# A change to a kernel

A Trainium2 kernel in raw Bass. Each change is traced through the code before it is run; then its result is given, and at the end why.

## The inputs

From the reference program:

~~~python
kernel_name = 'mk_decoder_postln_d1_seqx_r4_4b40fe'
~~~

The reference program's inputs, by name, type and shape:

~~~text
x: float32 [4, 1024, 256]
ctx_1024: float32 [4, 64, 256]
L0_attn_Wq: float32 [256, 256]
L0_attn_bq: float32 [256]
L0_attn_Wk: float32 [256, 256]
L0_attn_bk: float32 [256]
L0_attn_Wv: float32 [256, 256]
L0_attn_bv: float32 [256]
L0_attn_Wo: float32 [256, 256]
L0_attn_bo: float32 [256]
L0_xattn_Wq: float32 [256, 256]
L0_xattn_bq: float32 [256]
L0_xattn_Wkv: float32 [512, 256]
L0_xattn_bkv: float32 [512]
L0_xattn_Wo: float32 [256, 256]
L0_xattn_bo: float32 [256]
L0_ffn_ln1_w: float32 [256]
L0_ffn_ln1_b: float32 [256]
L0_ffn_w_qkv: float32 [256, 768]
L0_ffn_w_proj: float32 [256, 256]
L0_ffn_ln2_w: float32 [256]
L0_ffn_ln2_b: float32 [256]
L0_ffn_gate_w: float32 [256, 8]
L0_ffn_gate_b: float32 [8]
L0_ffn_w1: float32 [8, 256, 1024]
L0_ffn_w2: float32 [8, 1024, 256]
~~~

## The kernel

This version passes the check below. Parts that the changes do not touch are left out, as marked.

~~~python
from contextlib import ExitStack
import numpy as np
import concourse.bass as bass
from concourse import mybir
F32 = mybir.dt.float32
BF16 = mybir.dt.bfloat16
I32 = mybir.dt.int32
U32 = mybir.dt.uint32
ALU = mybir.AluOpType
ACT = mybir.ActivationFunctionType
AX = mybir.AxisListType
ds = bass.ds
B, S, D, H = 4, 1024, 256, 16
DK = D // H
P = 128
TPB = S // P
NT = B * TPB
# ... lines 18 to 23 left out
class Chain:
    def __init__(self, eng, sem, base=0):
        self.eng, self.sem, self.base, self.n = eng, sem, base, 0
    def link(self, ins):
        self.n += 1
        ins.then_inc(self.sem, 1)
        self.eng.wait_ge(self.sem, self.base + self.n)
def autocorrelation(nc, ctx, t, dram):
    def sb(name, shape, dt=F32):
        return ctx.enter_context(nc.sbuf_tensor("sb_" + name, shape, dt))
    def sem(name):
        return ctx.enter_context(nc.semaphore(name))
    X, ps = t["X"], t["ps"]
# ... lines 37 to 81 left out
    fold_steps, cross_steps, corr_steps, dve_steps, sort_steps = (sem("a_" + n) for n in (
# ... lines 83 to 85 left out
    with nc.Block() as block:
# ... lines 87 to 120 left out
        def _(pe):
# ... lines 122 to 134 left out
            def batch(b, last):
                pe.wait_ge(spectrum_T, 6 * (b + 1))
                for f in range(8):
                    r, q = f // 4, f % 4
                    if f < 4 and f % 2 == 0:
                        pe.wait_ge(corr_done, 2 + KT * b - 1 + f // 2)
                    elif f >= 4:
                        pe.wait_ge(qk_copied, 8 * b + f - 3)
                    for k in range(KT):
                        mm = pe.matmul(ps[4 + f % 4][:, :], xfT[:, k, r, q * P:(q + 1) * P], w_qk[:, k, :],
                                       start=(k == 0), stop=(k == KT - 1 and f != 3))
                    if f == 3:
                        mm = pe.matmul(ps[7][:, :], f0[:, :], b_qk[:, :], start=False, stop=True)
                    mm.then_inc(qk_done, 1)
                if not last:
                    forward(b + 1)
                pe.wait_ge(cross_done, b + 2)
                for c in range(KT):
                    cs = slice(c * P, (c + 1) * P)
                    for n, f in enumerate((0, 1, 4, 5)):
                        pe.matmul(ps[4 + 2 * c][:, :], cross[:, f, cs], inv_odd[:, n, :], start=(n == 0), stop=(n == 3))
                    for h in range(2):
                        for n in range(2):
                            mm = pe.matmul(ps[5 + 2 * c][:, h * 256:(h + 1) * 256], cross[:, 2 + h + 4 * n, cs],
                                           inv_even[:, 2 * h + n, :], start=(n == 0), stop=(n == 1))
                    mm.then_inc(inv_done, 1)
# ... lines 161 to 204 left out
        def _(act):
# ... lines 206 to 215 left out
            def batch(b, last):
                act.wait_ge(cross_done, b + 1)
                for f in range(8):
                    act.wait_ge(qk_done, 8 * b + f + 1)
                    act.activation(qk[:, f, :], ps[4 + f % 4][:, :], ACT.Identity).then_inc(qk_copied, 1)
                if not last:
                    turned(b + 1)
# ... lines 223 to 245 left out
        def _(dve):
# ... lines 247 to 255 left out
            def batch(b, last):
                if not last:
                    dve.wait_ge(spectrum, 4 * (b + 1))
                    folding(b + 1)
                dve.wait_ge(qk_copied, 8 * (b + 1))
                ch = Chain(dve, cross_steps, 4 * b)
                qr, kr, qi, ki = qk[:, 0:4, 0:D], qk[:, 0:4, D:2 * D], qk[:, 4:8, 0:D], qk[:, 4:8, D:2 * D]
                dve.tensor_tensor(cross[:, 4:8, :], qi, kr, ALU.mult)
                ch.link(dve.tensor_tensor(prod[:, :, :], qr, ki, ALU.mult))
                ch.link(dve.tensor_tensor(cross[:, 4:8, :], cross[:, 4:8, :], prod[:, :, :], ALU.subtract))
                dve.tensor_tensor(cross[:, 0:4, :], qr, kr, ALU.mult)
                ch.link(dve.tensor_tensor(prod[:, :, :], qi, ki, ALU.mult))
                ch.link(dve.tensor_tensor(cross[:, 0:4, :], cross[:, 0:4, :], prod[:, :, :], ALU.add))
                dve.tensor_copy(cross[0:1, 7, :], prod[0:1, 3, :])
                dve.tensor_tensor(cross[0:1, 3, :], qk[0:1, 3, 0:D], qk[0:1, 3, D:2 * D],
                                  ALU.mult).then_inc(cross_done, 1)
                ch = Chain(dve, corr_steps, 2 * KT * b)
                for c in range(KT):
                    dve.wait_ge(inv_done, KT * b + c + 1)
                    ch.link(dve.tensor_copy(prod[:, c, :], ps[5 + 2 * c][:, 256:512]))
                    dve.tensor_tensor(uv[:, c, 0, :], ps[5 + 2 * c][:, 0:256], prod[:, c, :], ALU.add)
                    ch.link(dve.tensor_tensor(uv[:, c, 1, :], prod[:, c, :], ps[5 + 2 * c][:, 0:256], ALU.subtract))
                    odd = ps[4 + 2 * c][:, :].rearrange("p (r n) -> p r n", r=2)
                    row = corr[:, ds(b * KT + c, 1), :].rearrange("p o (a r n) -> p (o a) r n", a=2, r=2)
                    dve.tensor_tensor(row[:, 0], uv[:, c, :, :], odd, ALU.add)
                    dve.tensor_tensor(row[:, 1], uv[:, c, :, :], odd, ALU.subtract).then_inc(corr_done, 1)
# ... lines 282 to 285 left out
            with dve.Fori(0, B - 1) as b:
                batch(b, False)
            batch(B - 1, True)
            ch = Chain(dve, dve_steps)
            dve.wait_ge(corr_done, 2 + G)
            for g in range(G):
                last = dve.max(m8[:, g, :], corr[:, g, :])
            ch.link(last)
            ch.link(dve.tensor_tensor(d8[:, :, :], m8[:, :, :], m8[:, :, 0:1].broadcast_to([P, G, TOP]), ALU.subtract))
            dve.sem_inc(diffs, 1)
            ch.link(dve.tensor_reduce(tail[:, 0:1], d8[:, :, TOP - 1], AX.X, ALU.max))
            dve.tensor_scalar(tail[:, 1:2], tail[:, 0:1], EXP_ZERO, None, ALU.is_ge).then_inc(tail_local, 1)
            dve.wait_ge(v_in, 80)
            for c in range(KT):
                dve.wait_ge(v_copied, c + 1)
                dve.tensor_tensor(
                    vblk[:, c, :, :].rearrange("p b (h i) -> p b h i", h=8),
                    vT[:, c, :].rearrange("p (b i) -> p b i", b=B).unsqueeze(2).broadcast_to([P, B, 8, DK]),
                    head_mask[:, :].unsqueeze(1).unsqueeze(3).broadcast_to([P, B, 8, DK]), ALU.mult).then_inc(vblk_done, 1)
# ... lines 305 to 307 left out
            ch.link(dve.tensor_reduce(wsum[:, :], e8[:, :, :], AX.X, ALU.add))
            ch.link(dve.reciprocal(wrec[:, :], wsum[:, :]))
            dve.wait_ge(zeroed, 2)
            ch.link(dve.tensor_tensor(w_sort[:, :, 0:TOP], e8[:, :, :],
                                      wrec[:, :].unsqueeze(2).broadcast_to([P, G, TOP]), ALU.mult))
# ... lines 313 to 315 left out
            with dve.If(general > 0):
                gs = Chain(dve, sort_steps)
                gs.link(dve.tensor_scalar(neg_m[:, :], m8[:, :, 0], -1.0, None, ALU.mult))
                STEPS = S // TOP
                for g in range(G):
                    with dve.Fori(0, STEPS) as i:
                        st = Chain(dve, sort_steps, 1 + g * STEPS * 2 + i * 2)
                        st.link(dve.max(cur8[:, :], corr[:, g, :]))
                        dve.tensor_copy(w_sort[:, g, ds(i * TOP, TOP)], cur8[:, :])
                        st.link(dve.match_replace(corr[:, g, :], cur8[:, :], corr[:, g, :], LOWEST))
                    dve.sem_inc(sorted_done, 1)
                for g in range(G):
                    dve.wait_ge(gen_exps, g + 1)
                    gs2 = Chain(dve, sort_steps, 1 + G * STEPS * 2 + g)
                    gs2.link(dve.reciprocal(wrec[:, g:g + 1], wsum[:, g:g + 1]))
                    dve.tensor_scalar(w_sort[:, g, :], w_sort[:, g, :], wrec[:, g:g + 1], None,
                                      ALU.mult).then_inc(gen_weights, 1)
                for b in range(B):
                    for i in range(1, TPB):
                        n = b * (TPB - 1) + i - 1
                        dve.wait_ge(gen_y, n + 1)
                        dve.tensor_tensor(X[:, b * TPB + i, :], X[:, b * TPB + i, :], ps[n % 4][:, 0:D],
                                          ALU.add).then_inc(gen_added, 1)
                dve.wait_ge(gen_added, B * (TPB - 1))
                dve.nop()
            dve.sem_inc(weights, 1)
            for b in range(B):
                dve.wait_ge(y_done, b + 1)
# ... lines 344 to 356 stand in the diff
def cross_attention(nc, ctx, t, dram):
    def sb(name, shape, dt=F32):
        return ctx.enter_context(nc.sbuf_tensor("sb_b_" + name, shape, dt))
    def sem(name):
        return ctx.enter_context(nc.semaphore("b_" + name))
    X, ps, pz, ident, neg_half = t["X"], t["ps"], t["pz"], t["ident"], t["neg_half"]
    C = dram["ctxT"].shape[1] // B
    HP = H // 2
# ... lines 365 to 375 left out
    ones_row = sb("ones_row", [1, P])
# ... lines 377 to 379 left out
    stats = sb("stats", [P, TPB, 6])
    mv = sb("mv", [P, TPB, 2])
    rstd = sb("rstd", [P, TPB])
    xs = sb("xs", [P, TPB, D])
# ... lines 384 to 391 left out
    w_in = sem("w_in")
    zeroed, k_done, k_copied, v_done = sem("zeroed"), sem("k_done"), sem("k_copied"), sem("v_done")
    kblk_done, vblk_done = sem("kblk_done"), sem("vblk_done")
    dve_steps = sem("dve_steps")
    spare = t["spare"]
    var_done, rstd_done, xs_done, xT_done, xT_copied, q_done, q_copied = (sem(n) for n in (
        "var_done", "rstd_done", "xs_done", "xT_done", "xT_copied", "q_done", "q_copied"))
    scores, shifted, probs, probsT, probsT_copied, pv, y_done, yT_done, yT_copied, out_done, res_done = (
        sem(n) for n in ("scores", "shifted", "probs", "probsT", "probsT_copied", "pv", "y_done", "yT_done",
                         "yT_copied", "out_done", "res_done"))
    loads = [
# ... lines 403 to 413 left out
    with nc.Block() as block:
        @block.sync
        def _(sp):
            for dst, src in loads:
                sp.dma_start(dst, src).then_inc(w_in, 16)
# ... lines 419 to 504 left out
        def _(act):
# ... lines 506 to 516 left out
            with act.Fori(0, B) as b:
# ... lines 518 to 526 left out
                for s in range(TPB + 2):
# ... lines 528 to 540 left out
                    if s < TPB:
                        act.wait_ge(shifted, n0 + s + 1)
                        act.activation(pr[:, s % 2, :, :], pr[:, s % 2, :, :], ACT.Exp,
                                       scale=float(DK) ** -0.5).then_inc(probs, 1)
        @block.vector
        def _(dve):
# ... lines 547 to 555 left out
            LINKS = 3 + 2 * TPB
            with dve.Fori(0, B) as b:
                n0 = b * TPB
                ch = Chain(dve, dve_steps, b * LINKS)
                tiles = X[:, ds(n0, TPB), :]
# ... lines 561 to 563 left out
                for n in range(TPB):
                    tp = dve.tensor_scalar(xs[:, n, :], tiles[:, n, :], mv[:, n, 0:1], rstd[:, n:n + 1],
                                           ALU.subtract, ALU.mult)
                tp.then_inc(xs_done, 1)
                for s in range(TPB + 2):
                    u, v = s - 1, s - 2
                    if s < TPB:
# ... lines 571 to 575 left out
                        dve.tensor_tensor(pr[:, s % 2, :, :], sc,
                                          mx[:, s % 2, :].unsqueeze(2).broadcast_to([P, H, C]), ALU.subtract).then_inc(shifted, 1)
                    if 0 <= u < TPB:
                        dve.wait_ge(pv, n0 + u + 1)
                        o = ps[6][:, 0:H * (DK + 1)].rearrange("p (h d) -> p h d", h=H)
                        ch.link(dve.reciprocal(rec[:, u % 2, :], o[:, :, DK]))
                        if u >= 2:
                            dve.wait_ge(yT_done, n0 + u - 1)
                        dve.tensor_tensor(y[:, u % 2, :].rearrange("p (h d) -> p h d", h=H), o[:, :, 0:DK],
                                          rec[:, u % 2, :].unsqueeze(2).broadcast_to([P, H, DK]), ALU.mult).then_inc(y_done, 1)
                    if 0 <= v < TPB:
                        dve.wait_ge(out_done, n0 + v + 1)
                        dve.tensor_tensor(tiles[:, v, :], xs[:, v, :], ps[7][:, D:2 * D], ALU.add).then_inc(res_done, 1)
                dve.wait_ge(res_done, 1 + n0 + TPB)
            assert ch.n == LINKS, ch.n
def project_qkv(nc, ctx, t, dram):
    def sb(name, shape, dt=F32):
        return ctx.enter_context(nc.sbuf_tensor("sb_c_" + name, shape, dt))
    def sem(name):
        return ctx.enter_context(nc.semaphore("c_" + name))
    X, ps, pz, ident, neg_half, v_all = t["X"], t["ps"], t["pz"], t["ident"], t["neg_half"], t["v_all"]
# ... lines 597 to 599 left out
    stats = sb("stats", [P, TPB, 6])
    mv = sb("mv", [P, TPB, 2])
    rstd = sb("rstd", [P, TPB])
    xs = sb("xs", [P, TPB, D])
    xT = sb("xT", [P, KT, S])
    parts = sb("parts", [P, 2, 3, S], BF16)
    rest = sb("rest", [P, 2, S])
    w_in, dve_steps = sem("w_in"), sem("dve_steps")
    spare = t["spare"]
    var_done, rstd_done, xs_done, xT_done, xT_copied = (sem(n) for n in (
        "var_done", "rstd_done", "xs_done", "xT_done", "xT_copied"))
    qk_done, high_done, rest_done, mid_done, low_done = (sem(n) for n in (
        "qk_done", "high_done", "rest_done", "mid_done", "low_done"))
    stored = [sem("stored0"), sem("stored1")]
    v_done, v_copied = sem("v_done"), sem("v_copied")
    U = 2 * KT
    loads = [(w[:, :, :], dram["w_qkv"].rearrange("(k p) n -> p k n", p=P)),
             (ln_w[:, :], dram["ln1_w"]), (ln_b[:, :], dram["ln1_b"])]
    with nc.Block() as block:
        @block.sync
        def _(sp):
            for q in stored:
                sp.sem_inc(q, 16)
            for dst, src in loads:
                sp.dma_start(dst, src).then_inc(w_in, 16)
            with sp.Fori(0, B) as b:
                for u in range(U):
                    dst = (dram["q_parts"], dram["k_parts"])[u // KT]
                    sp.wait_ge(high_done, U * b + u + 1)
                    sp.wait_ge(mid_done, U * b + u + 1)
                    sp.wait_ge(low_done, U * b + u + 1)
                    for i in range(3):
                        sp.dma_start(dst[i, ds(b * D + (u % KT) * P, P), :], parts[:, u % 2, i, :]).then_inc(stored[u % 2], 16)
            for q in stored:
# ... lines 634 to 651 stand in the diff
            with pe.Fori(0, B) as b:
                pe.wait_ge(xs_done, 2 * (b + 1))
                pe.wait_ge(v_copied, 1 + TPB // 2 * b)
                for n in range(TPB):
                    for k in range(KT):
                        tr = pe.transpose(ps[2 * (n // 4) + k][:, n % 4 * P:(n % 4 + 1) * P],
                                          xs[:, n, k * P:(k + 1) * P], ident[:, :])
                    if n % 4 == 3:
                        tr.then_inc(xT_done, 1)
                pe.wait_ge(xT_copied, 4 * (b + 1))
                for u in range(U):
                    if u >= 2:
                        pe.wait_ge(rest_done, 1 + U * b + u - 1)
                    else:
                        pe.wait_ge(rest_done, 1 + U * b)
# ... lines 667 to 670 left out
                    mm.then_inc(qk_done, 1)
                for n in range(TPB // 2):
                    for r in range(2):
                        i = 2 * n + r
                        for k in range(KT):
                            mm = pe.matmul(ps[n][:, r * D:(r + 1) * D], xT[:, k, i * P:(i + 1) * P],
                                           w[:, k, 2 * D:3 * D], start=(k == 0), stop=(k == KT - 1))
                    mm.then_inc(v_done, 1)
        @block.scalar
# ... lines 680 to 685 stand in the diff
                    for k in range(KT):
                        act.activation(xT[:, k, h * 512:(h + 1) * 512], ps[2 * h + k][:, :], ACT.Identity,
                                       bias=ln_b[:, k:k + 1], scale=ln_w[:, k:k + 1]).then_inc(xT_copied, 1)
                for u in range(U):
                    act.wait_ge(qk_done, U * b + u + 1)
# ... lines 691 to 696 stand in the diff
                                   ps[n][:, :].rearrange("p (r h d) -> p h r d", r=2, h=H), ACT.Identity).then_inc(v_copied, 1)
# ... lines 698 to 716 stand in the diff
                        dve.wait_ge(low_done, U * b + u - 1)
                    dve.scalar_tensor_tensor(out=rest[:, u % 2, :],
# ... lines 719 to 726 stand in the diff
    def sem(name):
        return ctx.enter_context(nc.semaphore("m_" + name))
    ps, ident, v_all, y_all = t["ps"], t["ident"], t["v_all"], t["y_all"]
    HEADS = B * H
    R = 6 * DK
    NB = 4
    q_s = sb("q", [R + 3, NB, S], BF16)
    k_s = sb("k", [R + 3, NB, S], BF16)
    v_s = sb("v", [P, 2, TPB, 32])
    pT = sb("pT", [P, 4, S])
    mx2 = sb("mx2", [P, 2, TPB, 2])
    neg_mx = sb("neg_mx", [P, 2, TPB])
    mxT = sb("mxT", [TPB, P])
    mx_rest = sb("mx_rest", [TPB, P])
    mx_parts = sb("mx_parts", [TPB, 2, 3, P], BF16)
    y_raw = sb("y_raw", [P, 256])
    rec = sb("rec", [P, 8])
    q_in = [sem(f"qk_in{i}") for i in range(NB)]
    max_in = [sem(f"max_in{i}") for i in range(NB)]
# ... lines 746 to 753 stand in the diff
            body(s, s, s // NB, 0)
        with eng.Fori(1, HEADS // NB) as it:
            for q in range(NB):
                body(it * NB + q, q, it, None)
        for s in range(HEADS, HEADS + 3):
            body(s, s % NB, s // NB, HEADS)
    def has(s, lag, edge):
        return edge is None or 0 <= s - lag < HEADS
    def turn(par, it, lag):
        return (par - lag) % NB, it + 1 - (1 if par < lag else 0)
    with nc.Block() as block:
        @block.sync
        def _(sp):
            def load(g, i):
                for dst, src, rows in ((q_s, "q_parts", ((0, 3), (0, 2), (0, 1))), (k_s, "k_parts", (0, 1, 2))):
                    at = 0
                    for n, r in zip((3, 2, 1), rows):
                        for j in range(n):
                            part = (r[0] + j) if src == "q_parts" else r
                            sp.dma_start(dst[at:at + DK, i, :], dram[src][part, ds(g * DK, DK), :]).then_inc(q_in[i], 16)
                            at += DK
            load(0, 0)
            def slot(s, par, it, edge):
                if has(s, -1, edge):
                    if not (edge == 0 and s + 1 < NB):
                        sp.wait_ge(scores2, 2 * TPB * (s + 2 - NB))
                    load(s + 1, (par + 1) % NB)
                if has(s, 1, edge):
                    i, _ = turn(par, it, 1)
                    sp.wait_ge(split_done, s)
                    for r in range(3):
                        sp.dma_start(q_s[R + r:R + r + 1, i, :].rearrange("o (t n) -> o t n", t=TPB),
                                     mx_parts[:, (par - 1) % 2, r, :]).then_inc(max_in[i], 16)
            for s in range(NB):
                slot(s, s, 0, 0)
            with sp.Fori(1, HEADS // NB - 1) as it:
                for q in range(NB):
                    slot(it * NB + q, q, it, None)
# ... lines 792 to 794 left out
        def _(pool):
            pool.memset(v_s[:, :, :, DK + 1:32], 0.0).then_inc(set_up, 1)
            pool.memset(v_s[:, :, :, DK:DK + 1], 1.0).then_inc(set_up, 1)
            pool.wait_ge(set_up, 3)
            def slot(s, par, it, edge):
                if has(s, 2, edge):
                    if not (edge == 0 and s - 4 < 0):
                        pool.wait_ge(pv, TPB * (s - 3))
# ... lines 803 to 808 stand in the diff
            pe.wait_ge(set_up, 3)
            def free_bank(read, g, par, j, edge):
                n = 2 * TPB * par + j
                if n == 0:
                    need = 2 * TPB * g
                elif n < 3:
                    need = 0
                else:
                    need = 2 * TPB * g + j - 2
                if not isinstance(need, int) or need > 0:
                    pe.wait_ge(read, need)
                return n % 3
            def sums(e, par2, m, edge_first):
                if m == 0 and not edge_first:
                    pe.wait_ge(y_copied, e)
                pe.wait_ge(exped, 2 * TPB * e + 2 * (m + 1))
# ... lines 825 to 828 left out
                mm.then_inc(pv, 1)
            def slot(s, par, it, edge):
                one, two, three = has(s, 0, edge), has(s, 2, edge), has(s, 3, edge)
                if one:
                    i, use = turn(par, it, 0)
                    pe.wait_ge(q_in[i], 12 * 16 * use)
                if two:
                    i2, use2 = turn(par, it, 2)
                for k in range(TPB):
                    if one:
                        for h in range(2):
                            j = 2 * k + h
                            bank = free_bank(maxed, s, par, j, edge)
                            pe.matmul(ps[bank][:, :], q_s[0:R, i, k * P:(k + 1) * P],
                                      k_s[0:R, i, h * 512:(h + 1) * 512], start=True, stop=True).then_inc(scores1, 1)
                    if two:
                        e = s - 2
                        if k == 0:
                            pe.wait_ge(max_in[i2], 48 * use2)
                            pe.wait_ge(v_in, e + 1)
                        for h in range(2):
                            j = 2 * k + h
                            bank = 3 + free_bank(exped, e, par, j, edge)
                            mm = pe.matmul(ps[bank][:, :], k_s[:, i2, k * P:(k + 1) * P],
                                           q_s[:, i2, h * 512:(h + 1) * 512], start=True, stop=True)
                            mm.then_inc(scores2, 1)
                    if k < 2:
                        if three:
                            sums(s - 3, (par - 3) % 2, TPB - 2 + k, False)
                    elif two:
                        sums(s - 2, par % 2, k - 2, edge == 0 and s == 2)
                    if k == 1 and has(s, 1, edge):
                        pe.wait_ge(neg_done, s)
                        if not (edge == 0 and s < 4):
                            pe.wait_ge(y_stored, s - 3)
                        pe.transpose(ps[7][0:TPB, 0:P], neg_mx[:, (par - 1) % 2, :], ident[:, :]).then_inc(mxT_done, 1)
                    if k == 4 and three:
                        pe.wait_ge(y_copied, s - 2)
                        if has(s, 1, edge):
                            pe.wait_ge(mxT_read, s)
                        else:
                            pe.wait_ge(y_stored, s - 3)
                        for r in range(2):
                            tr = pe.transpose(ps[7][:, r * P:(r + 1) * P], y_raw[:, r * P:(r + 1) * P], ident[:, :])
                        tr.then_inc(yT_done, 1)
            slots(pe, slot)
        @block.scalar
        def _(act):
            def slot(s, par, it, edge):
                two, three = has(s, 2, edge), has(s, 3, edge)
                for k in range(TPB):
                    if two:
                        e = s - 2
                        for h in range(2):
                            j = 2 * k + h
                            act.wait_ge(scores2, 2 * TPB * e + j + 1)
                            if h == 0 and not (edge == 0 and s == 2 and k < 4):
# ... lines 886 to 891 stand in the diff
                            act.wait_ge(yT_done, s - 3)
                        act.activation(y_raw[:, :], ps[6][:, 0:256], ACT.Identity).then_inc(y_copied, 1)
            slots(act, slot)
        @block.vector
        def _(dve):
# ... lines 897 to 934 stand in the diff
        return ctx.enter_context(nc.sbuf_tensor("sb_g_" + name, shape, dt))
    def sem(name):
        return ctx.enter_context(nc.semaphore("g_" + name))
    X, Z, ps, pz, ident, neg_half, y_all, logits = (t[n] for n in (
        "X", "Z", "ps", "pz", "ident", "neg_half", "y_all", "logits"))
    E = dram["gate_w"].shape[1]
    w = sb("w", [P, KT, D])
    w_gate = sb("w_gate", [P, KT, E])
    b_gate = sb("b_gate", [1, E])
    ln_w = sb("ln_w", [P, KT])
    ln_b = sb("ln_b", [P, KT])
    ones_row = sb("ones_row", [1, P])
    zeros = sb("zeros", [P, D])
    stats = sb("stats", [P, TPB, 6])
    mv = sb("mv", [P, TPB, 2])
    rstd = sb("rstd", [P, TPB])
# ... lines 951 to 953 left out
    zs = sb("zs", [P, TPB, D])
    zT = sb("zT", [P, KT, S])
    w_in, dve_steps, ready, cleared = sem("w_in"), sem("dve_steps"), sem("ready"), sem("cleared")
    ys_done, yT_done, yT_copied, out_done, res_done = (sem(n) for n in (
        "ys_done", "yT_done", "yT_copied", "out_done", "res_done"))
    spare, x3_added = t["spare"], sem("x3_added")
    var_done, rstd_done, zs_done, z_kept, zT_done, zT_copied, logits_done, logits_copied = (sem(n) for n in (
        "var_done", "rstd_done", "zs_done", "z_kept", "zT_done", "zT_copied", "logits_done", "logits_copied"))
    loads = [(w[:, :, :], dram["w_proj"].rearrange("(k p) n -> p k n", p=P)),
             (w_gate[:, :, :], dram["gate_w"].rearrange("(k p) n -> p k n", p=P)),
             (b_gate[:, :], dram["gate_b"]), (ln_w[:, :], dram["ln2_w"]), (ln_b[:, :], dram["ln2_b"])]
    with nc.Block() as block:
        @block.sync
        def _(sp):
            for dst, src in loads:
                sp.dma_start(dst, src).then_inc(w_in, 16)
            sp.wait_ge(ready, 2)
            sp.dma_start(dram["sorted"].rearrange("(j p) d -> p j d", p=P),
                         zeros[:, :].unsqueeze(1).broadcast_to([P, dram["sorted"].shape[0] // P, D])).then_inc(cleared, 16)
# ... lines 973 to 1000 stand in the diff
                                          ys[:, n, k * P:(k + 1) * P], ident[:, :])
# ... lines 1002 to 1014 stand in the diff
                        tr = pe.transpose(ps[2 * (n // 4) + k][:, n % 4 * P:(n % 4 + 1) * P],
                                          zs[:, n, k * P:(k + 1) * P], ident[:, :])
                    if n % 4 == 3:
# ... lines 1018 to 1066 stand in the diff
    def sem(name):
        return ctx.enter_context(nc.semaphore("r_" + name))
    ps, logits, dest, owner, Z = (t[n] for n in ("ps", "logits", "dest", "owner", "Z"))
    E = dram["gate_w"].shape[1]
    J = dram["sorted"].shape[0] // P
    before = sb("before", [P, P])
    every = sb("every", [P, P])
    prefer = sb("prefer", [P, E])
    starts = sb("starts", [P, NT])
# ... lines 1076 to 1090 left out
    w_in, ones_set, hot_done, counted, steps, dest_done, scattered = (sem(n) for n in (
        "w_in", "ones_set", "hot_done", "counted", "steps", "dest_done", "scattered"))
    loads = [(before[:, :], dram["before"]), (prefer[:, :], dram["prefer"]), (starts[:, :], dram["starts"]),
             (block_no[:, :], dram["block_no"])]
    with nc.Block() as block:
        @block.sync
        def _(sp):
            for dst, src in loads:
                sp.dma_start(dst, src).then_inc(w_in, 16)
        @block.gpsimd
        def _(pool):
            pool.memset(every[:, :], 1.0).then_inc(ones_set, 1)
            pool.wait_ge(dest_done, 1)
            for n in range(NT):
                pool.indirect_dma_start(dram["sorted"], bass.IndirectOffsetOnAxis(ap=dest[:, n:n + 1], axis=0),
                                        Z[:, n, :], None).then_inc(scattered, 16)
            pool.wait_ge(scattered, 16 * NT)
        @block.tensor
        def _(pe):
            pe.wait_ge(w_in, 16 * len(loads))
# ... lines 1111 to 1116 left out
        def _(dve):
            dve.wait_ge(w_in, 16 * len(loads))
            ch = Chain(dve, steps)
            def over_e(ap):
                return ap.unsqueeze(2).broadcast_to([P, NT, E])
            ch.link(dve.tensor_reduce(best[:, :], logits[:, :, :], AX.X, ALU.max))
            ch.link(dve.tensor_tensor(hot[:, :, :], logits[:, :, :], over_e(best[:, :]), ALU.is_equal))
# ... lines 1124 to 1153 left out
def experts(nc, ctx, t, dram):
    def sb(name, shape, dt=F32):
        return ctx.enter_context(nc.sbuf_tensor("sb_e_" + name, shape, dt))
    def sem(name):
        return ctx.enter_context(nc.semaphore("e_" + name))
    ps, pz, ident, owner = (t[n] for n in ("ps", "pz", "ident", "owner"))
    E, _, HID = dram["w1"].shape
    HT = HID // P
    J = dram["sorted"].shape[0] // P
    W = 3
# ... lines 1164 to 1175 left out
    stored = [sem(f"stored{i}") for i in range(W)]
    xT_done, xT_copied, h_done, h_copied, y_done, y_copied = (sem(n) for n in (
# ... lines 1178 to 1180 left out
    with nc.Block() as block:
# ... lines 1182 to 1212 left out
        def _(pe):
            def turn(j, it, q):
                pe.wait_ge(rows_in[q], 16 * (it + 1))
                pe.wait_ge(xT_copied, 2 * j)
                for k in range(KT):
                    tr = pe.transpose(ps[7][:, k * P:(k + 1) * P], x_in[:, q, k * P:(k + 1) * P], ident[:, :])
                tr.then_inc(xT_done, 1)
# ... lines 1220 to 1286 left out
def finish(nc, ctx, t, dram, out):
    def sb(name, shape, dt=F32):
        return ctx.enter_context(nc.sbuf_tensor("sb_f_" + name, shape, dt))
    def sem(name):
        return ctx.enter_context(nc.semaphore("f_" + name))
    X, dest, Y, neg_half = (t[n] for n in ("X", "dest", "Z", "neg_half"))
    stats = sb("stats", [P, TPB, 6])
    mv = sb("mv", [P, TPB, 2])
    rstd = sb("rstd", [P, TPB])
    gathered = [sem(f"gathered{b}") for b in range(B)]
    spare = t["spare"]
    summed, dve_steps, var_done, rstd_done, normed, stored = (sem(n) for n in (
        "summed", "dve_steps", "var_done", "rstd_done", "normed", "stored"))
    with nc.Block() as block:
# ... lines 1301 to 1312 left out
        def _(dve):
            ch = Chain(dve, dve_steps)
            for b in range(B):
                dve.wait_ge(gathered[b], 16 * TPB)
                tiles = X[:, b * TPB:(b + 1) * TPB, :]
# ... lines 1318 to 1321 left out
                for n in range(TPB):
                    tp = dve.tensor_scalar(tiles[:, n, :], tiles[:, n, :], mv[:, n, 0:1], rstd[:, n:n + 1],
# ... lines 1324 to 1331 left out
def decoder(nc, dram, out):
    E = dram["gate_w"].shape[1]
# ... lines 1334 to 1338 left out
    with ExitStack() as ctx:
        def sb(name, shape, dt=F32):
            return ctx.enter_context(nc.sbuf_tensor(name, shape, dt))
        t = {}
        pz = ctx.enter_context(nc.psum_tensor("banks", [P, 8, 512], F32))
        t["pz"], t["ps"] = pz, [pz[:, i, :] for i in range(8)]
        t["X"] = sb("X", [P, NT, D])
        t["ident"] = sb("ident_sb", [P, P])
        t["neg_half"] = sb("neg_half", [P, TPB])
        t["spare"] = ctx.enter_context(nc.semaphore("spare"))
# ... lines 1349 to 1360 left out
        with ExitStack() as attention:
            t["y_all"] = attention.enter_context(nc.sbuf_tensor("y_all", [P, B * H, TPB, DK], F32))
            with ExitStack() as own:
                t["v_all"] = own.enter_context(nc.sbuf_tensor("v_all", [P, B * H, TPB, DK], F32))
# ... lines 1365 to 1368 left out
            t["Z"] = attention.enter_context(nc.sbuf_tensor("Z", [P, NT, D], F32))
            t["logits"] = attention.enter_context(nc.sbuf_tensor("logits", [P, NT, E], F32))
            t["dest"] = attention.enter_context(nc.sbuf_tensor("dest", [P, NT], U32))
            t["owner"] = attention.enter_context(nc.sbuf_tensor("owner", [1, J], I32))
# ... lines 1373 to 1395 left out
def kernel(**inputs):
# ... lines 1397 to 1403 left out
    E = f["L0_ffn_gate_w"].shape[1]
# ... lines 1405 to 1442 left out
~~~

## The check

Each version is built for the chip and then run in the instruction-level simulator with its race detector on. The run must end, and the outputs must be finite and agree with the reference within bounds. A version can fail by a data race, a semaphore race, a deadlock, NaN or inf, wrong values, a read of memory that it has not written, or a refusal by the build. The simulator fills memory that was never written with NaN and refuses most reads of bytes that still belong to an earlier tile.

## Change 1, to the kernel above

~~~diff
--- before.py
+++ after.py
@@ -344,13 +344,13 @@
                 dve.tensor_tensor(X[:, b * TPB, :], X[:, b * TPB, :], ps[4 + b][:, 0:D], ALU.add)
 def alone(eng, spare):
     eng.sem_inc(spare, 1)
-def layer_stats(dve, ch, tiles, stats, mv, spare):
+def layer_stats(dve, ch, tiles, stats, mv, spare, count=TPB):
     alone(dve, spare)
-    for n in range(TPB):
+    for n in range(count):
         last = dve.bn_stats(stats[:, n, :], tiles[:, n, :])
     ch.link(last)
     alone(dve, spare)
-    for n in range(TPB):
+    for n in range(count):
         last = dve.bn_aggr(mv[:, n, :], stats[:, n, :])
     ch.link(last)
     ch.link(dve.tensor_scalar(mv[:, :, 1], mv[:, :, 1], EPS, None, ALU.add))
@@ -634,18 +634,21 @@
                 sp.wait_ge(q, 16 + 3 * 16 * B * U // 2)
         @block.gpsimd
         def _(pool):
-            with pool.Fori(0, B) as b:
-                for r in range(2):
-                    pool.wait_ge(var_done, 2 * b + r + 1)
-                    pool.tensor_tensor(rstd[:, :], mv[:, :, 1], neg_half[:, :], ALU.pow).then_inc(rstd_done, 1)
+            def scale(b, r):
+                pool.wait_ge(var_done, 2 * b + r + 1)
+                pool.tensor_tensor(rstd[:, :], mv[:, :, 1], neg_half[:, :], ALU.pow).then_inc(rstd_done, 1)
+            def units(b, last):
                 for u in range(U):
-                    pool.wait_ge(rest_done, 1 + U * b + u + 1)
-                    pool.wait_ge(stored[u % 2], 16 + 48 * (U // 2 * b + u // 2))
-                    alone(pool, spare)
-                    pool.tensor_copy(parts[:, u % 2, 1, :], rest[:, u % 2, :]).then_inc(mid_done, 1)
+                    if u % 2 == 0 and not last:
+                        scale(b + 1, u // 2)
                     pool.wait_ge(mid_done, U * b + u + 1)
                     pool.tensor_tensor(parts[:, u % 2, 2, :], rest[:, u % 2, :], parts[:, u % 2, 1, :],
                                        ALU.subtract).then_inc(low_done, 1)
+            scale(0, 0)
+            scale(0, 1)
+            with pool.Fori(0, B - 1) as b:
+                units(b, False)
+            units(B - 1, True)
         @block.tensor
         def _(pe):
             pe.wait_ge(w_in, 16 * len(loads))
@@ -680,6 +683,9 @@
         def _(act):
             act.sem_inc(v_copied, 1)
             act.wait_ge(w_in, 16 * len(loads))
+            def middle(b, u):
+                act.wait_ge(rest_done, 1 + U * b + u + 1)
+                act.activation(parts[:, u % 2, 1, :], rest[:, u % 2, :], ACT.Identity).then_inc(mid_done, 1)
             with act.Fori(0, B) as b:
                 for h in range(2):
                     act.wait_ge(xT_done, 2 * b + h + 1)
@@ -691,6 +697,9 @@
                     act.wait_ge(stored[u % 2], 16 + 48 * (U // 2 * b + u // 2))
                     act.activation(parts[:, u % 2, 0, :], pz[:, 4 + 2 * (u % 2):6 + 2 * (u % 2), :].rearrange("p q n -> p (q n)"),
                                    ACT.Identity, scale=float(DK) ** -0.5 if u < KT else 1.0).then_inc(high_done, 1)
+                    if u >= 1:
+                        middle(b, u - 1)
+                middle(b, U - 1)
                 for n in range(TPB // 2):
                     act.wait_ge(v_done, TPB // 2 * b + n + 1)
                     act.activation(v_all[:, ds(b * H, H), 2 * n:2 * n + 2, :],
@@ -698,19 +707,18 @@
         @block.vector
         def _(dve):
             dve.sem_inc(rest_done, 1)
-            LINKS = 6
-            with dve.Fori(0, B) as b:
-                ch = Chain(dve, dve_steps, b * LINKS)
+            def norm(b, r):
+                ch = Chain(dve, dve_steps, 6 * b + 3 * r)
                 tiles = X[:, ds(b * TPB, TPB), :]
-                for r in range(2):
-                    layer_stats(dve, ch, tiles, stats, mv, spare)
-                    dve.sem_inc(var_done, 1)
-                    dve.wait_ge(rstd_done, 2 * b + r + 1)
-                    for n in range(TPB):
-                        tp = dve.tensor_scalar((tiles, xs)[r][:, n, :], tiles[:, n, :], mv[:, n, 0:1], rstd[:, n:n + 1],
-                                               ALU.subtract, ALU.mult)
-                    tp.then_inc(xs_done, 1)
-                    dve.wait_ge(xs_done, 2 * b + r + 1)
+                layer_stats(dve, ch, tiles, stats, mv, spare)
+                dve.sem_inc(var_done, 1)
+                dve.wait_ge(rstd_done, 2 * b + r + 1)
+                for n in range(TPB):
+                    tp = dve.tensor_scalar((tiles, xs)[r][:, n, :], tiles[:, n, :], mv[:, n, 0:1], rstd[:, n:n + 1],
+                                           ALU.subtract, ALU.mult)
+                tp.then_inc(xs_done, 1)
+                dve.wait_ge(xs_done, 2 * b + r + 1)
+            def units(b, last):
                 for u in range(U):
                     dve.wait_ge(high_done, U * b + u + 1)
                     if u >= 2:
@@ -719,8 +727,14 @@
                                              in0=pz[:, 4 + 2 * (u % 2):6 + 2 * (u % 2), :].rearrange("p q n -> p (q n)"),
                                              scalar=float(DK) ** -0.5 if u < KT else 1.0, in1=parts[:, u % 2, 0, :],
                                              op0=ALU.mult, op1=ALU.subtract).then_inc(rest_done, 1)
+                    if u % 2 == 0 and not last:
+                        norm(b + 1, u // 2)
                 dve.wait_ge(low_done, U * (b + 1))
-            assert ch.n == LINKS, ch.n
+            norm(0, 0)
+            norm(0, 1)
+            with dve.Fori(0, B - 1) as b:
+                units(b, False)
+            units(B - 1, True)
 def self_attention(nc, ctx, t, dram):
     def sb(name, shape, dt=F32):
         return ctx.enter_context(nc.sbuf_tensor("sb_m_" + name, shape, dt))
@@ -746,8 +760,8 @@
     set_up, v_in, scores1, maxed, neg_done, mxT_done, mxT_read, split_done = (sem(n) for n in (
         "set_up", "v_in", "scores1", "maxed", "neg_done", "mxT_done", "mxT_read", "split_done"))
     y_rec, spare = sem("y_rec"), t["spare"]
-    scores2, exped, pv, y_copied, yT_done, y_stored, dve_steps = (sem(n) for n in (
-        "scores2", "exped", "pv", "y_copied", "yT_done", "y_stored", "dve_steps"))
+    scores2, exped, pv, y_copied, yT_done, y_stored, pool_steps = (sem(n) for n in (
+        "scores2", "exped", "pv", "y_copied", "yT_done", "y_stored", "pool_steps"))
     LINKS1 = 3
     def slots(eng, body):
         for s in range(NB):
@@ -803,6 +817,19 @@
                     alone(pool, spare)
                     pool.tensor_copy(v_s[:, par % 2, :, 0:DK],
                                      v_all[:, ds(s - 2, 1), :, :].rearrange("p o n d -> p (o n) d")).then_inc(v_in, 1)
+                if has(s, 1, edge):
+                    c = Chain(pool, pool_steps, (s - 1) * LINKS1)
+                    mp = mx_parts[:, (par - 1) % 2, :, :]
+                    i, use = turn(par, it, 3)
+                    if not (edge == 0 and s < 3):
+                        pool.wait_ge(max_in[i], 48 * use)
+                    pool.wait_ge(mxT_read, s)
+                    alone(pool, spare)
+                    c.link(pool.tensor_copy(mp[:, 0, :], mxT[:, :]))
+                    c.link(pool.tensor_tensor(mx_rest[:, :], mxT[:, :], mp[:, 0, :], ALU.subtract))
+                    alone(pool, spare)
+                    c.link(pool.tensor_copy(mp[:, 1, :], mx_rest[:, :]))
+                    pool.tensor_tensor(mp[:, 2, :], mx_rest[:, :], mp[:, 1, :], ALU.subtract).then_inc(split_done, 1)
             slots(pool, slot)
         @block.tensor
         def _(pe):
@@ -886,6 +913,11 @@
                                 act.wait_ge(pv, TPB * e + k - 3)
                             act.activation(pT[:, k % 4, h * 512:(h + 1) * 512], ps[3 + (2 * TPB * par + j) % 3][:, :],
                                            ACT.Exp).then_inc(exped, 1)
+                    if k == 2 and has(s, 1, edge):
+                        act.wait_ge(mxT_done, s)
+                        if not (edge == 0 and s < 2):
+                            act.wait_ge(split_done, s - 1)
+                        act.activation(mxT[:, :], ps[7][0:TPB, 0:P], ACT.Identity).then_inc(mxT_read, 1)
                     if k == 1 and three:
                         act.wait_ge(pv, TPB * (s - 2))
                         if not (edge == 0 and s == 3):
@@ -897,38 +929,25 @@
             dve.memset(k_s[R:R + 3, :, :], 1.0).then_inc(set_up, 1)
             def slot(s, par, it, edge):
                 one, three = has(s, 0, edge), has(s, 3, edge)
-                for k in range(TPB):
+                for j in range(2 * TPB):
                     if one:
-                        for h in range(2):
-                            j = 2 * k + h
-                            dve.wait_ge(scores1, 2 * TPB * s + j + 1)
-                            dve.tensor_reduce(mx2[:, par % 2, k, h:h + 1], ps[(2 * TPB * par + j) % 3][:, :], AX.X, ALU.max).then_inc(maxed, 1)
-                    if k == 1 and has(s, 1, edge):
-                        c = Chain(dve, dve_steps, (s - 1) * LINKS1)
-                        mp = mx_parts[:, (par - 1) % 2, :, :]
-                        i, use = turn(par, it, 3)
-                        dve.wait_ge(mxT_done, s)
-                        dve.tensor_copy(mxT[:, :], ps[7][0:TPB, 0:P]).then_inc(mxT_read, 1)
-                        if not (edge == 0 and s < 3):
-                            dve.wait_ge(max_in[i], 48 * use)
-                        dve.wait_ge(mxT_read, s)
-                        c.link(dve.tensor_copy(mp[:, 0, :], mxT[:, :]))
-                        c.link(dve.tensor_tensor(mx_rest[:, :], mxT[:, :], mp[:, 0, :], ALU.subtract))
-                        c.link(dve.tensor_copy(mp[:, 1, :], mx_rest[:, :]))
-                        dve.tensor_tensor(mp[:, 2, :], mx_rest[:, :], mp[:, 1, :], ALU.subtract).then_inc(split_done, 1)
-                    if k == 4 and three:
+                        dve.wait_ge(scores1, 2 * TPB * s + j + 1)
+                        dve.tensor_reduce(mx2[:, par % 2, j // 2, j % 2:j % 2 + 1], ps[(2 * TPB * par + j) % 3][:, :],
+                                          AX.X, ALU.max).then_inc(maxed, 1)
+                    if j == 0 and has(s, 1, edge):
+                        dve.wait_ge(maxed, 2 * TPB * s)
+                        dve.tensor_reduce(neg_mx[:, (par - 1) % 2, :], mx2[:, (par - 1) % 2, :, :], AX.X, ALU.max,
+                                          negate=True).then_inc(neg_done, 1)
+                    yt = ps[7][:, 0:256].rearrange("p (r j d) -> p j r d", r=2, j=4)
+                    if j == 10 and three:
                         dve.wait_ge(yT_done, s - 2)
-                        yt = ps[7][:, 0:256].rearrange("p (r j d) -> p j r d", r=2, j=4)
                         dve.reciprocal(rec[:, :].rearrange("p (j r) -> p j r", j=4), yt[:, :, :, DK]).then_inc(y_rec, 1)
+                    if j == 11 and three:
                         dve.wait_ge(y_rec, s - 2)
                         dve.tensor_tensor(
                             y_all[:, ds(s - 3, 1), :, :].rearrange("p o (j r) d -> p (o j) r d", j=4), yt[:, :, :, 0:DK],
                             rec[:, :].rearrange("p (j r) -> p j r", j=4).unsqueeze(3).broadcast_to([P, 4, 2, DK]),
                             ALU.mult).then_inc(y_stored, 1)
-                if one:
-                    dve.wait_ge(maxed, 2 * TPB * (s + 1))
-                    dve.tensor_reduce(neg_mx[:, par % 2, :], mx2[:, par % 2, :, :], AX.X, ALU.max,
-                                      negate=True).then_inc(neg_done, 1)
             slots(dve, slot)
 def gate(nc, ctx, t, dram):
     def sb(name, shape, dt=F32):
@@ -973,28 +992,36 @@
             sp.wait_ge(cleared, 16)
         @block.gpsimd
         def _(pool):
-            pool.sem_inc(z_kept, 1)
             pool.memset(ones_row[:, :], 1.0).then_inc(ready, 1)
             pool.memset(zeros[:, :], 0.0).then_inc(ready, 1)
             pool.wait_ge(ready, 2)
-            with pool.Fori(0, B) as b:
+            pool.sem_inc(x3_added, 1)
+            def gather_heads(b):
                 pool.wait_ge(yT_done, 1 + 2 * b)
                 alone(pool, spare)
                 pool.tensor_copy(ys[:, :, :].rearrange("p n (h d) -> p h n d", h=H), y_all[:, ds(b * H, H), :, :]).then_inc(ys_done, 1)
+            def batch(b, more):
                 pool.wait_ge(var_done, b + 1)
                 pool.tensor_tensor(rstd[:, :], mv[:, :, 1], neg_half[:, :], ALU.pow).then_inc(rstd_done, 1)
+                if more:
+                    gather_heads(b + 2)
                 pool.wait_ge(zs_done, b + 1)
                 alone(pool, spare)
-                pool.tensor_copy(Z[:, ds(b * TPB, TPB), :], zs[:, :, :]).then_inc(z_kept, 1)
                 pool.tensor_tensor(X[:, ds(b * TPB, TPB), :], X[:, ds(b * TPB, TPB), :], x3[:, :, :], ALU.add).then_inc(x3_added, 1)
+            gather_heads(0)
+            gather_heads(1)
+            with pool.Fori(0, B - 2) as b:
+                batch(b, True)
+            batch(B - 2, False)
+            batch(B - 1, False)
         @block.tensor
         def _(pe):
             pe.sem_inc(yT_done, 1)
-            pe.wait_ge(w_in, 16 * len(loads))
-            pe.wait_ge(ready, 2)
-            with pe.Fori(0, B) as b:
+            pe.sem_inc(zT_done, 1)
+            def project(b):
                 pe.wait_ge(ys_done, b + 1)
-                pe.wait_ge(zT_copied, 1 + 4 * b)
+                if not isinstance(b, int):
+                    pe.wait_ge(logits_copied, b)
                 for n in range(TPB):
                     for k in range(KT):
                         tr = pe.transpose(ps[2 * (n // 4) + k][:, n % 4 * P:(n % 4 + 1) * P],
@@ -1002,13 +1029,15 @@
                     if n % 4 == 3:
                         tr.then_inc(yT_done, 1)
                 pe.wait_ge(yT_copied, 2 * (b + 1))
-                pe.wait_ge(logits_copied, 1 + b)
                 for n in range(TPB):
+                    if n == 0:
+                        pe.wait_ge(res_done, 1 + TPB // 2 * b)
                     for k in range(KT):
                         mm = pe.matmul(ps[4 + n // 2][:, n % 2 * D:(n % 2 + 1) * D], yT[:, k, n * P:(n + 1) * P],
                                        w[:, k, :], start=(k == 0), stop=(k == KT - 1))
                     if n % 2 == 1:
                         mm.then_inc(out_done, 1)
+            def score(b):
                 pe.wait_ge(zs_done, b + 1)
                 for n in range(TPB):
                     for k in range(KT):
@@ -1018,49 +1047,66 @@
                         tr.then_inc(zT_done, 1)
                 pe.wait_ge(zT_copied, 1 + 4 * (b + 1))
                 for n in range(TPB):
-                    pe.matmul(ps[4][:, n * E:(n + 1) * E], ones_row[:, :], b_gate[:, :], start=True, stop=False)
+                    pe.matmul(ps[0][:, n * E:(n + 1) * E], ones_row[:, :], b_gate[:, :], start=True, stop=False)
                     for k in range(KT):
-                        mm = pe.matmul(ps[4][:, n * E:(n + 1) * E], zT[:, k, n * P:(n + 1) * P], w_gate[:, k, :],
+                        mm = pe.matmul(ps[0][:, n * E:(n + 1) * E], zT[:, k, n * P:(n + 1) * P], w_gate[:, k, :],
                                        start=False, stop=(k == KT - 1))
                 mm.then_inc(logits_done, 1)
+            pe.wait_ge(w_in, 16 * len(loads))
+            pe.wait_ge(ready, 2)
+            project(0)
+            with pe.Fori(0, B - 1) as b:
+                project(b + 1)
+                score(b)
+            score(B - 1)
         @block.scalar
         def _(act):
-            act.sem_inc(logits_copied, 1)
-            act.sem_inc(zT_copied, 1)
-            act.wait_ge(w_in, 16 * len(loads))
-            with act.Fori(0, B) as b:
+            def first(b):
                 for h in range(2):
                     act.wait_ge(yT_done, 1 + 2 * b + h + 1)
                     act.activation(yT[:, :, h * 512:(h + 1) * 512], pz[:, 2 * h:2 * h + 2, :], ACT.Identity).then_inc(yT_copied, 1)
+            def second(b):
+                act.wait_ge(zs_done, b + 1)
+                act.activation(Z[:, ds(b * TPB, TPB), :], zs[:, :, :], ACT.Identity).then_inc(z_kept, 1)
                 for h in range(2):
-                    act.wait_ge(zT_done, 2 * b + h + 1)
+                    act.wait_ge(zT_done, 1 + 2 * b + h + 1)
                     for k in range(KT):
                         act.activation(zT[:, k, h * 512:(h + 1) * 512], ps[2 * h + k][:, :], ACT.Identity,
                                        bias=ln_b[:, k:k + 1], scale=ln_w[:, k:k + 1]).then_inc(zT_copied, 1)
                 act.wait_ge(logits_done, b + 1)
-                act.activation(logits[:, ds(b * TPB, TPB), :], ps[4][:, 0:TPB * E].rearrange("p (n e) -> p n e", n=TPB),
+                act.activation(logits[:, ds(b * TPB, TPB), :], ps[0][:, 0:TPB * E].rearrange("p (n e) -> p n e", n=TPB),
                                ACT.Identity).then_inc(logits_copied, 1)
+            act.wait_ge(w_in, 16 * len(loads))
+            act.sem_inc(zT_copied, 1)
+            act.sem_inc(logits_copied, 1)
+            act.sem_inc(z_kept, 1)
+            first(0)
+            with act.Fori(0, B - 1) as b:
+                first(b + 1)
+                second(b)
+            second(B - 1)
         @block.vector
         def _(dve):
-            LINKS = 3
+            dve.sem_inc(res_done, 1)
             with dve.Fori(0, B) as b:
-                ch = Chain(dve, dve_steps, b * LINKS)
+                ch = Chain(dve, dve_steps, b * 3)
                 tiles = X[:, ds(b * TPB, TPB), :]
                 for n in range(TPB // 2):
                     dve.wait_ge(out_done, TPB // 2 * b + n + 1)
+                    if n == 0:
+                        dve.wait_ge(x3_added, 1 + b)
                     dve.tensor_tensor(x3[:, 2 * n:2 * n + 2, :], tiles[:, 2 * n:2 * n + 2, :],
                                       ps[4 + n][:, :].rearrange("p (r d) -> p r d", r=2), ALU.add).then_inc(res_done, 1)
-                dve.wait_ge(res_done, TPB // 2 * (b + 1))
+                dve.wait_ge(res_done, 1 + TPB // 2 * (b + 1))
                 layer_stats(dve, ch, x3, stats, mv, spare)
                 dve.sem_inc(var_done, 1)
                 dve.wait_ge(rstd_done, b + 1)
                 dve.wait_ge(z_kept, 1 + b)
+                dve.wait_ge(zT_done, 1 + 2 * b)
                 for n in range(TPB):
                     tp = dve.tensor_scalar(zs[:, n, :], x3[:, n, :], mv[:, n, 0:1], rstd[:, n:n + 1],
                                            ALU.subtract, ALU.mult)
                 tp.then_inc(zs_done, 1)
-                dve.wait_ge(x3_added, b + 1)
-            assert ch.n == LINKS, ch.n
 def route(nc, ctx, t, dram):
     def sb(name, shape, dt=F32):
         return ctx.enter_context(nc.sbuf_tensor("sb_r_" + name, shape, dt))
~~~

### Trace

**Step 1. The diff in order.**
- `layer_stats` gains `count=TPB`. No printed caller passes it.
- `project_qkv`, pool: `scale(b, r)` writes `rstd`. `units` keeps only the low part. Batch b+1's scaling moves into batch b.
- `project_qkv`, act: `middle(b, u)` writes `parts[:, u%2, 1]` and increments `mid_done`.
- `project_qkv`, dve: `norm(b+1, u//2)` runs inside `units(b)` after u=0 and u=2. It touches `stats`, `mv`, `X`, `xs`.
- `self_attention`: `dve_steps` becomes `pool_steps`. The split of `mxT` moves to pool, and the read of `ps[7]` into `mxT` moves to act at k==2. The `neg_mx` reduce moves to j==0 of the next slot. The y division moves to j==10 and j==11.
- `gate`: pool gathers heads two batches ahead. PE runs project(b+1) before score(b). The logits move from `ps[4]` to `ps[0]`. The Z copy moves to act. The waits on `zT_copied`, `logits_copied`, `res_done`, `x3_added` and `zT_done` are rearranged.

**Step 2. Does project_qkv deadlock?** U=4. Pool order is scale(b+1,0), low0, low1, scale(b+1,1), low2, low3. DVE order is rest0, norm(b+1,0), rest1, rest2 (waits low_done 4b+1), norm(b+1,1), rest3 (waits 4b+2). Act order is high0, high1, mid0, high2, mid1, high3, mid2, mid3. high2 needs `stored[0]` for u=0, hence low0, hence mid0, which act has already issued. high3 needs low1, hence mid1, also already issued. Every wait points backwards, so there is no cycle.

**Step 3. project_qkv buffers.** `parts[...,1]` for u is written after act's own `act.wait_ge(stored[u % 2], ...)` for that u. The low part follows `pool.wait_ge(mid_done, U*b+u+1)`, so it inherits both `stored` and `rest_done`. `rest` for u+2 waits on the low part of u, and that implies mid. The turn of a batch is closed by `dve.wait_ge(low_done, U * (b + 1))`.

**Step 4. May norm(b+1,1) write `xs` while PE still transposes batch b?** DVE has passed `high_done` of batch b. That follows `qk_done`, which follows PE's `wait_ge(xT_copied, 4*(b+1))`, hence the transposes. `rstd` is rewritten only after `var_done`, which DVE raises after its wait on `xs_done`. Chain bases 6b+3r give 0, 3, 6, ..., 21 with three links each, agreeing with the old count of 6 per batch.

**Step 5. self_attention, `neg_mx`.** In slot s, DVE reduces head s j=0 (needs scores1 16s+1), then waits maxed 16s and reduces head s-1. PE's `neg_done, s` at k==1 comes after it issued scores1 j=0, so it can be met. At s=64 `one` is false, and maxed 1024 is the complete count. `neg_mx[(s-1)%2]` was last transposed for head s-3 in slot s-2, and PE's later scores1 covers that.

**Step 6. `mxT`, `mx_parts` and `ps[7]`.** Act waits `mxT_done, s`, and from s=2 also `split_done, s-1`, before overwriting `mxT`. Pool waits `mxT_read, s` and, from s=3, max_in of head s-3. At s=3, `turn(3,0,3)` gives slot 0, use 1, value 48. At s=64 it gives i=1, use 16, which is head 61. Both counts are right. `mx_rest` is ordered through `split_done` to act and back through `mxT_read`. Pool takes only SBUF operands here; PSUM is read by act, as the Trainium skill's page on PSUM requires. PE's y transposes at k==4 wait `mxT_read, s`, and the next mxT transpose waits `y_stored, s-3`, so bank 7 alternates safely.

**Step 7. Does slot s of self_attention block?** Pool does the v copy before the split, so PE's `v_in` is met. Act reaches k==2 after y_copied at k==1. PE needs y_copied at k==2 and mxT_read at k==4. DVE's j==10 wait on yT_done follows scores1 j=10, which PE issues at k=5, after the y transposes. No cycle arises.

**Step 8. gate, progress.** Pool: gather(0), gather(1) (yT_done 3), then batch(0): var_done 1, rstd, gather(2) (yT_done 5, the transposes of project(1)), zs_done 1, add. PE: project(0), project(1), score(0). project(1)'s matmuls wait res_done 5, which DVE gives in b=0 before its stats. DVE b=1 waits x3_added 2, from batch(0). This runs through.

**Step 9. gate, SBUF reuse.** `zs` is rewritten after `z_kept, 1+b` (act's copy) and `zT_done, 1+2b` (PE's transposes). `x3` is guarded by `x3_added, 1+b`. `yT` and `zT` are rewritten after later transposes in PE order. `ys` is guarded by yT_done 1+2b.

**Step 10. gate, banks 0 to 3.** The logits now lie in `ps[0]`, which transposes also write. What protects act's copy `logits[...] <- ps[0]`?
- project(1), b=0: logits_copied >= 1, the initial increment; no logits exist yet.
- score(0), then project(2): waits logits_copied 2, so copy 0 is finished.
- score(1), then project(3): waits 3, so copy 1 is finished.
- score(2), then the final `score(B - 1)`: no project stands between them. It begins with only `pe.wait_ge(zs_done, b + 1)`, value 4, then transposes n=0, k=0 into `ps[0][:, 0:128]`.

**Step 11. Does zs_done 4 imply logits copy 2 by another path?** DVE b=3 waits out_done up to 16 (project(3), earlier on PE), x3_added 4 (pool's add for batch 2), rstd_done 4, z_kept 4 and zT_done 7. z_kept 4 is raised at the head of act's `second(2)`, before its zT copies and before `act.wait_ge(logits_done, b + 1)`. zT_done 7 is score(2)'s transposes, also before its logits matmuls. No route passes through logits_copied 4. PE can therefore finish score(2)'s matmuls, find zs_done at 4 and write `ps[0]` while act reads columns 0:8E of it. The PSUM page of the Trainium skill calls a TensorE write against a ScalarE read in one bank and quadrant a collision.

**Step 12. The rest of gate.** Within score(b), `zT_copied, 1+4(b+1)` covers the zT reads before the logits matmuls enter `ps[0]`. project(b+1)'s `yT_copied` wait frees banks 0 to 3 for score(b). Banks 4 to 7 wait on all four res_done increments.

**Step 13. Weighing.** Earlier blocks trace clean, and no cycle or bad count appears. The one gap is between score(2) and score(3): the transpose write to `ps[0]` and act's logits copy of batch 2 have no ordering edge. Timing may separate them on some schedules, but a detector that looks for ordering should report them. The forecast is a data race on PSUM bank 0, with wrong logits only as the secondary form.

Verdict before the run: it fails with a data race (chance of passing: 7 in 100).

### Result

The version failed with a data race.

~~~text
PsumBankConflict: PSUM bank conflict (core 0): Activation READ(banks) and the earlier PE WRITE(banks) both use PSUM bank 0, partitions 0-31, and nothing orders them: the earlier instruction is PE instruction #5800 and engine Activation is only synchronized with PE instructions through #5793.
Prior Instruction I-5381 :  PE Matmult out=[dt.float32@banks_set+384:[[4096, 128], [1, 128]]] in=[dt.float32@ident_sb_set:[[128, 128], [1, 128]], dt.float32@sb_g_zs_set+768:[[2048, 128], [1, 128]]] start_tensor_calc=True stop_tensor_calc=True is_transpose=True tile_size=(128, 128) tile_position=(0, 0) 
Current Instruction I-5472 : ACT Activation out=[dt.float32@logits_set:R[Activation_tmp_5470][[256, 128], [1, 64]]] in=[dt.float32@banks_set:[[4096, 128], [1, 64]], 0, 1, 0] func=ActivationFunctionType.Identity  update:S[g_logits_copied]++1
~~~

## Trying a fix

Step 10 found this: PE #5800, the `zs` transpose into columns 384:512 of bank 0, is n=3, k=0 of `score(B - 1)`. The Activation read is the batch 2 `logits` copy. PE must first wait for `logits_copied` 4, the initial count plus three copies.

~~~diff
--- before.py
+++ after.py
@@ -1059,4 +1059,5 @@
                 project(b + 1)
                 score(b)
+            pe.wait_ge(logits_copied, B)
             score(B - 1)
         @block.scalar
~~~

The fourth count is raised by the copy of batch 2, so every later write to bank 0 follows that read. No cycle arises: the copy needs `logits_done` 3, which `score(2)` raises before PE reaches the wait. The fifth increment needs the later `logits_done` 4, so the new wait has no semaphore race. Inside the loop the waits of `project` already cover the bank. The remaining risk is a fault in the stages after `gate`, or wrong values, that the stop hid. Chance of passing: 92 in 100.

The patched version passed the check.

The run confirms that `pe.wait_ge(logits_copied, B)` cures the fault in the simulator; the patched version was not run on a chip. It adds one real edge and keeps the whole change. It gives up only the overlap of the batch 2 `logits` copy with the transposes of `score(B - 1)`. The other place is the head of `score(b)`, with count `1 + b`; inside the loop that wait adds no order beyond `project(b + 1)`.

## Why change 1 failed

The deciding rule is in the Trainium skill's page on PSUM: a TensorE write and a ScalarE read of one bank and quadrant must be ordered. Before the change the logits had `ps[4]`, guarded by `pe.wait_ge(logits_copied, 1 + b)` before the projection matmuls. A chip could be harmed too: an overlap raises a collision error and gives wrong read data, and an early transpose at n=0, k=0 would also overwrite the logits columns.

The trace in hindsight. The forecast was right. Step 10 found the missing `project` between score(2) and score(3), and step 11 closed the indirect paths: recounted, `z_kept` 4, `zT_done` 7, `x3_added` 4 and `out_done` 16 all come without `logits_copied` 4. The patched version, with only one wait added, also bears out in the simulator the verdicts of steps 2 to 9 on progress and reuse.

To carry over. When the last call of a stage is peeled off a software-pipelined loop and its result lies in a PSUM bank or another buffer that is written again, check that the peeled call still gets the ordering that the neighbouring stage supplies inside the loop.
